# A change to a kernel

A Trainium2 kernel in raw Bass. Each change is traced through the code before it is run; then its result is given, and at the end why.

## The inputs

From the reference program:

~~~python
kernel_name = 'mk_recurrent_d2_jaxref_r8_0e2e03'
~~~

The reference program's inputs, by name, type and shape:

~~~text
L0_attn_x: float32 [32, 256, 128]
L0_attn_Wg_w: float32 [128, 128]
L0_attn_Wg_b: float32 [128]
L0_attn_Wr_w: float32 [128, 128]
L0_attn_Wr_b: float32 [128]
L0_attn_Wk_w: float32 [128, 128]
L0_attn_Wk_b: float32 [128]
L0_attn_Wv_w: float32 [128, 128]
L0_attn_Wv_b: float32 [128]
L0_attn_Wo_w: float32 [128, 128]
L0_attn_Wo_b: float32 [128]
L0_attn_mg: float32 [128]
L0_attn_mr: float32 [128]
L0_attn_mk: float32 [128]
L0_attn_mv: float32 [128]
L0_attn_w: float32 [16, 8]
L0_attn_u: float32 [16, 8]
L0_ffn_W1: float32 [8, 128, 512]
L0_ffn_b1: float32 [8, 512]
L0_ffn_W2: float32 [8, 512, 128]
L0_ffn_b2: float32 [8, 128]
L1_attn_Wqkv: float32 [384, 128]
L1_attn_Wproj: float32 [128, 128]
L1_attn_bproj: float32 [128]
L1_ffn_gate_w: float32 [8, 128]
L1_ffn_gate_b: float32 [8]
L1_ffn_w1: float32 [8, 128, 128]
L1_ffn_b1: float32 [8, 128]
L1_ffn_w2: float32 [8, 128, 128]
L1_ffn_b2: float32 [8, 128]
L1_ffn_w3: float32 [8, 128, 128]
L1_ffn_b3: float32 [8, 128]
~~~

## The kernel

This version passes the check below. Parts that the changes do not touch are left out, as marked.

~~~python
import concourse.bass as bass
from concourse import mybir
from contextlib import ExitStack
P = 128
TB = 4
NT = TB * P
SEQ = 256
NSEQ = NT // SEQ
H, HD = 16, 8
E = 8
FF = 512
FC = FF // P
EPS = 1e-5
C_MIX = 0
C_BR, C_BK, C_BV, C_U, C_W = 4, 5, 6, 7, 8
C_LB1 = 9
C_LB2 = C_LB1 + E
C_BG = C_LB2 + E
NCOL = C_BG + 1
PE_AV = (0, 2)
G_, R_, K_, V_ = 0, 1, 2, 3
MIXED = (R_, G_)
RW = P + 1
NU = 6
class Signal:
    def __init__(self, sem, per, start=0):
        self.sem, self.per, self.start = sem, per, start
    def at(self, i, n):
        return i * self.per + (n + self.start)
class Chain:
    def __init__(self, eng, sem):
        self.eng, self.sem, self.base, self.n, self.i, self.per, self.first = eng, sem, 0, 0, 0, 0, 0
    def enter(self, i, per, start=0):
        self.base += self.n
        self.first = start * per
        self.i, self.per, self.n = i, per, 0
    def leave(self, blocks):
        assert self.n == self.per, f"chain: {self.n} steps, not {self.per}"
        self.base += blocks * self.per
        self.i, self.per, self.n, self.first = 0, 0, 0, 0
    def add(self, ins):
        ins.then_inc(self.sem, 1)
        self.n += 1
        return ins
    def link(self, ins):
        self.add(ins)
        self.eng.wait_ge(self.sem, self.i * self.per + (self.base + self.n - self.first))
def two_layers(nc, x, w4, wo, w1b, w2, wqkv, wproj, gate, l1, l2, l3, cols, rows, b2, b3, consts, out):
    fp = mybir.dt.float32
    i32 = mybir.dt.int32
    ALU = mybir.AluOpType
    ACT = mybir.ActivationFunctionType
    X = mybir.AxisListType.X
    ntok = x.shape[0]
    NTILE = ntok // P
    NB = ntok // NT
    NTL = -(-(NTILE + E - 1) // NU) * NU
    NONE = 1 << 24
    WB = FF + FC
    xs = nc.dram_tensor("xs", [NTL * P, RW], fp).ap()
    gs = nc.dram_tensor("gs", [ntok, P], fp).ap()
    ctx = ExitStack()
    with ctx:
        def sb(name, shape, dt=fp):
            return ctx.enter_context(nc.sbuf_tensor(name, shape, dt))
        def bank(name):
            return ctx.enter_context(nc.psum_tensor(name, [P, 512], fp))
        def sem(name):
            return ctx.enter_context(nc.semaphore(name))
        def signal(name, per=1, start=0):
            return Signal(sem(name), per, start)
        x_all = sb("x_all", [P, NTILE, P])
# ... lines 73 to 95 left out
        gateb_bc = rows_sb[:, 2 * P:2 * P + E]
# ... lines 97 to 103 left out
        center = sb("center", [P, P])
# ... lines 105 to 109 left out
        WORK = 16384
        work = sb("work", [P, WORK])
        used = [0]
        def part(n):
            used[0] += n
            assert used[0] <= WORK
            return work[:, used[0] - n:used[0]]
        def lay(ap, pat, **kw):
            return ap.rearrange(pat, **kw)
        banks = [bank(f"bank{n}") for n in range(8)]
# ... lines 120 to 137 left out
        th = [part(NT) for _ in range(2)]
# ... lines 139 to 141 left out
        v1, kv, acc, wkv, rw, sq, o, oT = (part(NT) for _ in range(8))
# ... lines 143 to 155 left out
        prod = part(H * H * HD)
        av = [part(H * H * HD) for _ in range(2)]
        S = [part(H * H) for _ in range(2)]
        A = [part(H * H) for _ in range(2)]
        mx = [part(H) for _ in range(2)]
        den, rden = part(TB * H), part(TB * H)
        red = part(P)
        o1, oT1, th1, gy = (part(NT) for _ in range(4))
        y = [part(NT) for _ in range(2)]
        ysc = [part(NT) for _ in range(2)]
        h1s = [part(NT) for _ in range(2)]
        gw = [lay(part(TB * E), "p (j e) -> p j e", j=TB) for _ in range(5)]
        cw_ = [lay(part(TB * E), "p (j e) -> p j e", j=TB) for _ in range(2)]
        sm = [part(TB) for _ in range(4)]
        nmr_all, hbp = part(NTILE), part(P)
# ... lines 171 to 178 left out
        dve_own, act_own = sem("dve_own"), sem("act_own")
# ... lines 180 to 194 left out
        a_rw = signal("a_rw")
        a_th = signal("a_th")
        a_c = signal("a_c")
# ... lines 198 to 201 left out
        a_oTp = signal("a_oTp")
        a_oT = signal("a_oT")
# ... lines 204 to 222 left out
        b_lgs = signal("b_lgs")
        b_ex = signal("b_ex")
        b_cw = signal("b_cw")
# ... lines 226 to 234 left out
        b_av = signal("b_av", TB)
        b_avp = signal("b_avp", max(1, len(PE_AV)))
        b_avr = signal("b_avr", max(1, TB - len(PE_AV)))
        b_of = signal("b_of", TB)
        b_oTp = signal("b_oTp")
# ... lines 240 to 252 left out
        def hid(n, e, edge=False):
            if n == 1:
                return 1 if edge else 2 * e
            return 2 * e + 3 - edge
        def tiles(i):
            return bass.ds(i * TB, TB)
        def tile_of(i, j):
            return bass.ds(i * TB + j, 1)
        def col(n):
            return cols_sb[:, n:n + 1]
        def byt(ap):
            return ap.rearrange("p (j d) -> p j d", j=TB)
        def byseq(ap):
            return ap.rearrange("p (b t) -> p b t", b=NSEQ)
        def av_summed(t):
            pe = [u for u in range(TB) if u in PE_AV]
            no = [u for u in range(TB) if u not in PE_AV]
            return (b_avp, pe.index(t) + 1) if t in pe else (b_avr, no.index(t) + 1)
        block = ctx.enter_context(nc.Block())
        NX = 4
        CH = NTILE // NX
# ... lines 274 to 276 left out
        NI = NTL // NU
        W_ALL, WB_ALL, WE_ALL = 16 * 8, 16 * 7, 16 * 3
# ... lines 279 to 320 left out
        def _(pool):
# ... lines 322 to 324 left out
            nc.gpsimd.memset(fill, 0.0)
            nc.gpsimd.iota(tid[:, :], pattern=[[P, NTILE]], base=0, channel_multiplier=1).then_inc(tid_ready, 1)
            nc.gpsimd.drain()
            nc.gpsimd.memset(fill[:, :, P:RW].bitcast(i32), NONE).then_inc(fill_ready, 1)
            pool.wait_ge(fill_done, 16 * (NTL // 9))
            def scatter(n, p):
                pool.wait_ge(a_xn.sem, a_xn.at(n, 1))
                pool.sem_inc(pool_turn, 1)
                for j in range(TB):
                    nc.gpsimd.indirect_dma_start(xs, bass.IndirectOffsetOnAxis(idx[p][:, j:j + 1], 0), xnrow[p][:, j, :], None).then_inc(a_scat[p], 16)
            def add_bias(n):
                pool.wait_ge(a_se.sem, a_se.at(n, 1))
                nc.gpsimd.tensor_tensor(s_all[:, tiles(n), :], s_all[:, tiles(n), :], bo_bc.unsqueeze(1).to_broadcast([P, TB, P]), ALU.add).then_inc(a_bo.sem, 1)
            def differences(n, p, first=False):
                pool.wait_ge(a_xnT.sem, a_xnT.at(n, 1))
                if not first:
                    pool.wait_ge(a_mix.sem, a_mix.at(n, 0))
                nc.gpsimd.tensor_tensor(byseq(diff), xnT[p][:, :, 1:SEQ + 1], xnT[p][:, :, 0:SEQ], ALU.subtract).then_inc(a_d.sem, 1)
            scatter(0, 0)
            differences(0, 0, first=True)
            scatter(1, 1)
            differences(1, 1)
            scatter(2, 0)
            differences(2, 0)
            scatter(3, 1)
# ... lines 350 to 358 left out
            with pool.Fori(0, NI) as i:
                for u in range(NU):
                    pool.wait_ge(e_g.sem, e_g.at(i * NU + u, 1))
                    pool.sem_inc(pool_turn, 1)
                    nc.gpsimd.indirect_dma_start(gs, bass.IndirectOffsetOnAxis(xsb[u][:, P:RW].bitcast(i32), 0), gout[u], None,
                                                 bounds_check=ntok - 1, oob_is_err=False).then_inc(e_sc[u], 16)
            for c in range(NX):
                pool.wait_ge(sg_ready, c + 1)
                c_ = slice(c * CH, (c + 1) * CH)
                nc.gpsimd.tensor_tensor(x_all[:, c_, :], x_all[:, c_, :], s_all[:, c_, :], ALU.add).then_inc(x1_ready, 1)
            def weigh_v(i, t, first):
                pool.wait_ge(b_a.sem, b_a.at(i, t + 1))
                s_, n = av_summed((t + 2) % TB)
                if t >= 2:
                    pool.wait_ge(s_.sem, s_.at(i, n))
                elif not first:
                    pool.wait_ge(s_.sem, s_.at(i, n - s_.per))
                a_b = A[t % 2].rearrange("p (h g) -> p g h", h=H).unsqueeze(3).to_broadcast([P, H, H, HD])
                v_b = kvs[:, t, :, HD:2 * HD].unsqueeze(2).to_broadcast([P, H, H, HD])
                nc.gpsimd.tensor_tensor(av[t % 2].rearrange("p (g h d) -> p g h d", g=H, h=H), a_b, v_b, ALU.mult).then_inc(b_av.sem, 1)
            def add_expert(i, p, e):
                if e == 0:
                    pool.wait_ge(b_yi.sem, b_yi.at(i, 1))
                else:
                    pool.wait_ge(b_ya.sem, b_ya.at(i, e))
                pool.wait_ge(b_ys.sem, b_ys.at(i, e + 1))
                nc.gpsimd.tensor_tensor(y[p], y[p], ysc[e % 2], ALU.add).then_inc(b_ya.sem, 1)
            def add_x(i):
                pool.wait_ge(b_sp.sem, b_sp.at(i, 1))
                nc.gpsimd.tensor_tensor(byt(sp1), byt(sp1), hbp.unsqueeze(1).to_broadcast([P, TB, P]), ALU.add).then_inc(b_sb.sem, 1)
                pool.wait_ge(b_sb.sem, b_sb.at(i, 1))
                pool.wait_ge(b_gy.sem, b_gy.at(i, 1))
                nc.gpsimd.tensor_tensor(fin, sp1, gy, ALU.mult).then_inc(b_fin.sem, 1)
                pool.wait_ge(b_fin.sem, b_fin.at(i, 1))
                pool.wait_ge(out_done, i * 16 + 16)
                nc.gpsimd.tensor_tensor(obuf[:, :, :], byt(fin), x_all[:, tiles(i), :], ALU.add).then_inc(b_out.sem, 1)
            def layer1(i, p, first=False):
                if not first:
                    add_expert(i - 1, 1 - p, 7)
                weigh_v(i, 0, first)
                add_expert(i, p, 0)
                for t in range(1, TB):
                    add_expert(i, p, 2 * t - 1)
                    weigh_v(i, t, first)
                    add_expert(i, p, 2 * t)
                if not first:
                    add_x(i - 1)
# ... lines 406 to 413 left out
        def _(act):
# ... lines 415 to 423 left out
            av_(rstd_all[:, :], mv_all[:, :, 1], ACT.Sqrt, bias=eps1[:, 0:1]).then_inc(sd_ready, 1)
            def copy_xnT(n, p):
                act.wait_ge(a_xT.sem, a_xT.at(n, 1))
                tp = banks[0][:, :].rearrange("p (b t) -> p b t", b=NSEQ)
                av_(xnT[p][:, :, 1:SEQ + 1], tp, ACT.Copy)
                av_(xnT[p][:, :, 0:1], tp[:, :, SEQ - 1:SEQ], ACT.Copy).then_inc(a_xnT.sem, 1)
            def values0(n):
                act.wait_ge(a_proj.sem, a_proj.at(n, 1))
                av_(v1, banks[1][:, :], ACT.Identity, bias=col(C_BV)).then_inc(a_v.sem, 1)
            def gate0(n, p):
                act.wait_ge(a_proj.sem, a_proj.at(n, 4))
                av_(th[p], banks[4][:, :], ACT.Tanh, bias=hbg[:, :], scale=0.5).then_inc(a_th.sem, 1)
            def out0(n):
                act.wait_ge(a_s.sem, a_s.at(n, 1))
                av_(s_all[:, tiles(n), :], byt(banks[6][:, :]), ACT.Copy).then_inc(a_se.sem, 1)
            def block0(i, p, first=False, left=3):
                act.wait_ge(a_c.sem, a_c.at(i, 1))
                av_(sq, banks[5][:, :], ACT.Square).then_inc(a_sq.sem, 1)
                if left >= 2:
                    copy_xnT(i + 2, p)
                act.wait_ge(a_vs.sem, a_vs.at(i, 1))
                av_(sd, vs, ACT.Sqrt, bias=eps1[:, 1:2], scale=4.0 / HD).then_inc(a_sd.sem, 1)
                if left >= 1:
                    values0(i + 1)
                if not first:
                    out0(i - 1)
                if left >= 1:
                    gate0(i + 1, 1 - p)
# ... lines 452 to 463 left out
            def rows_T(k, b):
                act.wait_ge(e_T.sem, e_T.at(k, 1))
                av_(xsT[b], banks[0][:, b * P:(b + 1) * P], ACT.Copy).then_inc(e_xs.sem, 1)
            def tile0(k, u, first=False, last=False):
                b = u % 2
                act.wait_ge(e_h.sem, e_h.at(k, 1))
# ... lines 470 to 489 left out
            av_(rstd_all[:, :], mv_all[:, :, 1], ACT.Sqrt, bias=eps1[:, 0:1]).then_inc(sd2_ready, 1)
            def normalise1(i, first=False):
                if not first:
                    act.wait_ge(b_xT.sem, b_xT.at(i, 0))
                for j in range(TB):
                    t = tile_of(i, j)
                    r = av_(xn1[:, j, :], x_all[:, t, :], ACT.Identity, scale=rstd_all[:, t], bias=nmr_all[:, t])
                r.then_inc(b_xn.sem, 1)
            def copy_sp(i):
                act.wait_ge(b_s.sem, b_s.at(i, 1))
                act.wait_ge(b_fin.sem, b_fin.at(i, 0))
                av_(sp1, banks[3][:, :], ACT.Copy, scale=0.5).then_inc(b_sp.sem, 1)
            def relu_hidden(i, n, e, edge=False):
                k = hid(n, e, edge)
                act.wait_ge(b_h.sem, b_h.at(i, k))
                av_((h1s, h2s)[n - 1][e % 2][:, :], banks[4 + k % 2][:, :], ACT.Relu,
                    bias=col((C_LB1, C_LB2)[n - 1] + e)).then_inc(b_hs.sem, 1)
            def weigh_expert(i, p, e):
                act.wait_ge(b_y.sem, b_y.at(i, e + 1))
                act.wait_ge(b_ya.sem, b_ya.at(i, e - 1))
                for j in range(TB):
                    r = av_(ysc[e % 2][:, j * P:(j + 1) * P], banks[6][:, j * P:(j + 1) * P], ACT.Copy, scale=cw_[p][:, j, e:e + 1])
                r.then_inc(b_ys.sem, 1)
            def hidden_step(i, e, last=False):
                if e < E - 1:
                    relu_hidden(i, 1, e + 1)
                elif not last:
                    relu_hidden(i + 1, 1, 0)
                relu_hidden(i, 2, e, last)
            def expert_step(i, p, e, first=False, last=False):
                hidden_step(i, e, last)
                if e:
                    weigh_expert(i, p, e - 1)
                elif not first:
                    weigh_expert(i - 1, 1 - p, E - 1)
            def exps(i, t):
                act.wait_ge(b_sc.sem, b_sc.at(i, t + 1))
                av_(A[t % 2], S[t % 2], ACT.Exp, scale=0.125).then_inc(b_a.sem, 1)
            def copy_kv(i, t, first):
                act.wait_ge(b_qkvp.sem, b_qkvp.at(i, t + 1))
                if not first:
                    act.wait_ge(b_av.sem, b_av.at(i, t + 1 - TB))
                av_(kvs[:, t], banks[1 + t % 2][:, 0:3 * P].rearrange("p (h c) -> p h c", h=H)[:, :, HD:3 * HD], ACT.Copy).then_inc(b_kv.sem, 1)
            def copy_xT(i, p):
                act.wait_ge(b_xT.sem, b_xT.at(i, 1))
                av_(xT[p], banks[0][:, :], ACT.Copy).then_inc(b_xq.sem, 1)
            def copy_oT(i):
                act.wait_ge(b_oTp.sem, b_oTp.at(i, 1))
                av_(oT1, banks[0][:, :], ACT.Copy).then_inc(b_oT.sem, 1)
            def tanh1(i, p):
                act.wait_ge(b_ya.sem, b_ya.at(i, E))
                av_(th1, y[p], ACT.Tanh, scale=0.5).then_inc(b_th.sem, 1)
            def start_y(i, p):
                act.wait_ge(b_y0.sem, b_y0.at(i, 1))
                av_(y[p], banks[3][:, :], ACT.Copy).then_inc(b_yi.sem, 1)
            def copy_wT(i):
                act.wait_ge(b_cwTp.sem, b_cwTp.at(i, 1))
                av_(wT[:, :], banks[3][0:E, :], ACT.Copy).then_inc(b_cwT.sem, 1)
            def exp_gate(i):
                act.wait_ge(b_lgs.sem, b_lgs.at(i, 1))
                av_(gw[1], gw[0], ACT.Exp).then_inc(b_ex.sem, 1)
            def layer1(i, p, first=False, last=False):
                copy_kv(i, 1, first)
                expert_step(i, p, 0, first)
                hidden_step(i, 1)
                copy_wT(i)
                weigh_expert(i, p, 0)
                exps(i, 0)
                start_y(i, p)
                copy_kv(i, 2, first)
                expert_step(i, p, 2)
                if not first:
                    tanh1(i - 1, 1 - p)
                    copy_oT(i - 1)
                if not last:
                    normalise1(i + 1)
                exps(i, 1)
                expert_step(i, p, 3)
                copy_kv(i, 3, first)
                if not last:
                    copy_xT(i + 1, 1 - p)
                expert_step(i, p, 4)
                exps(i, 2)
                if not first:
                    copy_sp(i - 1)
                expert_step(i, p, 5)
                if not last:
                    copy_kv(i + 1, 0, False)
                    exp_gate(i + 1)
                expert_step(i, p, 6)
                exps(i, 3)
                expert_step(i, p, 7, last=last)
# ... lines 582 to 597 left out
        def _(dve):
# ... lines 599 to 605 left out
            def stats(c):
                with dve.Fori(c * CH // 8, (c + 1) * CH // 8) as i:
                    for j in range(8):
                        t = bass.ds(i * 8 + j, 1)
                        v.bn_stats(st_all[:, t, :], x_all[:, t, :])
# ... lines 611 to 640 left out
            def last_biases0():
                link(v.tensor_tensor(b2p[:, :, :], b2_bc[:, 0:E, :], b2_bc[:, 1:E + 1, :], ALU.add))
                link(v.tensor_scalar(b2p[:, :, :], b2p[:, :, :], 0.5, None, ALU.mult))
            def routing():
# ... lines 645 to 659 left out
                full = [P, NTILE, E]
                v.tensor_tensor(oh3, iota.unsqueeze(1).to_broadcast(full), c_0.unsqueeze(2).to_broadcast(full), ALU.is_equal).then_inc(onehot_ready, 1)
                weights0()
                dve.wait_ge(counts_done, 1)
# ... lines 664 to 687 left out
            def rows0(n, p, before):
                if before is not None:
                    dve.wait_ge(a_scat[p], before * (16 * TB))
                    dve.wait_ge(a_xT.sem, a_xT.at(n - 1, 0))
                link(v.tensor_copy(idx[p], pos_i[:, tiles(n)]))
                v.tensor_copy(xnrow[p][:, :, P:RW].bitcast(i32), tid[:, tiles(n)].unsqueeze(2))
                for j in range(TB):
                    t = tile_of(n, j)
                    last = v.tensor_scalar(xnrow[p][:, j, 0:P], x_all[:, t, :], mv_all[:, t, 0], rstd_all[:, t], ALU.subtract, ALU.mult)
                last.then_inc(a_xn.sem, 1)
            def kv0(n):
                dve.wait_ge(a_v.sem, a_v.at(n, 1))
                dve.wait_ge(a_proj.sem, a_proj.at(n, 2))
                link(v.scalar_tensor_tensor(kv, banks[2][:, :], col(C_BK), v1, ALU.add, ALU.mult))
            def wkv0(n):
                for b in range(NSEQ):
                    s_ = slice(b * SEQ, (b + 1) * SEQ)
                    last = v.tensor_tensor_scan(acc[:, s_], decay[:, :], kv[:, s_], 0.0, ALU.mult, ALU.add)
                link(last)
                link(v.scalar_tensor_tensor(wkv, kv, col(C_U), acc, ALU.mult, ALU.add))
                dve.wait_ge(a_proj.sem, a_proj.at(n, 3))
                v.scalar_tensor_tensor(rw, banks[3][:, :], col(C_BR), wkv, ALU.add, ALU.mult).then_inc(a_rw.sem, 1)
            def mix0(n, p):
                dve.wait_ge(a_d.sem, a_d.at(n, 1))
                for m in MIXED:
                    last = v.scalar_tensor_tensor(byseq(mix[m][p]), byseq(diff), col(C_MIX + m), xnT[p][:, :, 0:SEQ], ALU.mult, ALU.add)
                last.then_inc(a_mix.sem, 1)
            def block0(i, p, before, first=False, left=3):
                dve.wait_ge(a_sq.sem, a_sq.at(i, 1))
                v.tensor_reduce(vs, sq.rearrange("p (h d) -> p h d", d=HD), X, ALU.add).then_inc(a_vs.sem, 1)
                if left >= 3:
                    rows0(i + 3, 1 - p, before)
                dve.wait_ge(a_sd.sem, a_sd.at(i, 1))
                link(v.reciprocal(rh, sd))
                v.tensor_tensor(o.rearrange("p (h d) -> p h d", d=HD), banks[5][:, :].rearrange("p (h d) -> p h d", d=HD),
                                rh.unsqueeze(2).to_broadcast([P, TB * H, HD]), ALU.mult).then_inc(a_o.sem, 1)
                if left >= 1:
                    kv0(i + 1)
                    wkv0(i + 1)
                if left >= 2:
                    dve.wait_ge(a_proj.sem, a_proj.at(i, 4))
                    mix0(i + 2, p)
                dve.wait_ge(a_oTp.sem, a_oTp.at(i, 1))
                dve.wait_ge(a_th.sem, a_th.at(i, 1))
                v.scalar_tensor_tensor(oT, th[p], 1.0, banks[7][:, :], ALU.add, ALU.mult).then_inc(a_oT.sem, 1)
            dve.wait_ge(tid_ready, 1)
            rows0(0, 0, None)
            rows0(1, 1, None)
            mix0(0, 0)
            mix0(1, 1)
            last_biases0()
            rows0(2, 0, 1)
            kv0(0)
            wkv0(0)
            block0(0, 0, 1, first=True)
            with dve.Fori(0, (NB - 4) // 2) as r:
                own.enter(r, 2 * 5)
                for p in (1, 0):
# ... lines 746 to 749 left out
            def class_weights(k, b):
                c = dve.value_load(tcls[0:1, bass.ds(k, 1)], min_val=0, max_val=E - 1)
                v.tensor_copy(wc[b], w1x[:, bass.ds(c, 2), :]).then_inc(e_wc.sem, 1)
            def outputs0(k, b):
                c = dve.value_load(tcls[0:1, bass.ds(k, 1)], min_val=0, max_val=E - 1)
                dve.wait_ge(e_y.sem, e_y.at(k, 1))
                v.scalar_tensor_tensor(ye[b].unsqueeze(1), banks[6 + b][:, 0:P].unsqueeze(1), 0.5, b2p[:, bass.ds(c, 1), :], ALU.mult, ALU.add).then_inc(e_yv.sem, 1)
            def silu0(k, u):
                b = u % 2
                dve.wait_ge(e_th.sem, e_th.at(k, 1))
                v.scalar_tensor_tensor(gout[u], the[b], 1.0, ye[b], ALU.add, ALU.mult).then_inc(e_g.sem, 1)
            def tile0(k, u, first=False, copy=True):
                b = u % 2
                dve.wait_ge(e_h.sem, e_h.at(k, 2))
# ... lines 764 to 771 left out
                    class_weights(k + 2, b)
                if not first:
                    silu0(k - 1, (u - 1) % NU)
            dve.wait_ge(we_in, WE_ALL)
            dve.wait_ge(a_se.sem, a_se.at(NB, 0))
            for p in range(2):
                dve.wait_ge(a_scat[p], NB // 2 * 16 * TB)
# ... lines 779 to 801 left out
            link(v.reciprocal(rstd_all[:, :], rstd_all[:, :]))
            v.tensor_scalar(hbp[:, :], bp_bc, 0.5, None, ALU.mult)
            v.scalar_tensor_tensor(nmr_all[:, :], mv_all[:, :, 0], -1.0, rstd_all[:, :], ALU.mult, ALU.mult).then_inc(norm_ready, 1)
            def scores(i, t):
                dve.wait_ge(b_kv.sem, b_kv.at(i, t + 1))
                q_b = banks[1 + t % 2][:, 0:3 * P].rearrange("p (h c) -> p h c", h=H)[:, :, 0:HD].unsqueeze(2).to_broadcast([P, H, H, HD])
                k_b = kvs[:, t, :, 0:HD].unsqueeze(1).to_broadcast([P, H, H, HD])
                v.tensor_tensor(prod.rearrange("p (h g d) -> p h g d", h=H, g=H), q_b, k_b, ALU.mult).then_inc(b_qk.sem, 1)
                dve.wait_ge(b_qk.sem, b_qk.at(i, t + 1))
                s3 = S[t % 2].rearrange("p (h g) -> p h g", h=H)
                link(v.tensor_reduce(S[t % 2], prod.rearrange("p (s d) -> p s d", d=HD), X, ALU.add))
                link(v.tensor_reduce(mx[t % 2], s3, X, ALU.max))
                v.tensor_tensor(s3, s3, mx[t % 2].unsqueeze(2).to_broadcast([P, H, H]), ALU.subtract).then_inc(b_sc.sem, 1)
            def denominators(i, t):
                dve.wait_ge(b_a.sem, b_a.at(i, t + 1))
                t_ = slice(t * H, (t + 1) * H)
                link(v.tensor_reduce(den[:, t_], A[t % 2].rearrange("p (h g) -> p h g", h=H), X, ALU.add))
                link(v.reciprocal(rden[:, t_], den[:, t_]))
            def heads_out(i, t):
                s_, n = av_summed(t)
                if t in PE_AV:
                    dve.wait_ge(s_.sem, s_.at(i, n))
                    src = banks[7][:, t * P:(t + 1) * P]
                else:
                    dve.wait_ge(b_av.sem, b_av.at(i, t + 1))
                    v.tensor_reduce(red, av[t % 2].rearrange("p (g o) -> p o g", g=H), X, ALU.add).then_inc(b_avr.sem, 1)
                    dve.wait_ge(s_.sem, s_.at(i, n))
                    src = red
                v.tensor_tensor(o1[:, t * P:(t + 1) * P].rearrange("p (h d) -> p h d", d=HD), src.rearrange("p (h d) -> p h d", d=HD),
                                rden[:, t * H:(t + 1) * H].unsqueeze(2).to_broadcast([P, H, HD]), ALU.mult).then_inc(b_of.sem, 1)
            lg, ex, pr, oh, sc = gw
            m_, r_, z_, z2 = sm
            rv = rev.unsqueeze(1).to_broadcast([P, TB, E])
            def b_(a):
                return a.unsqueeze(2).to_broadcast([P, TB, E])
            def logits(i):
                dve.wait_ge(b_lg.sem, b_lg.at(i, 1))
                link(v.tensor_tensor(lg, banks[0][:, 0:TB * E].rearrange("p (j e) -> p j e", j=TB),
                                     gateb_bc.unsqueeze(1).to_broadcast([P, TB, E]), ALU.add))
                link(v.tensor_reduce(m_, lg, X, ALU.max))
                v.tensor_tensor(lg, lg, b_(m_), ALU.subtract).then_inc(b_lgs.sem, 1)
            def routed(i, p, first=False):
                dve.wait_ge(b_ex.sem, b_ex.at(i, 1))
                link(v.tensor_reduce(z_, ex, X, ALU.add))
                link(v.reciprocal(z2, z_))
                link(v.tensor_tensor(pr, ex, b_(z2), ALU.mult))
                link(v.tensor_reduce(m_, pr, X, ALU.max))
                link(v.tensor_tensor(oh, pr, b_(m_), ALU.is_equal))
                link(v.tensor_tensor(sc, oh, rv, ALU.mult))
                link(v.tensor_reduce(r_, sc, X, ALU.max))
                link(v.tensor_tensor(oh, rv, b_(r_), ALU.is_equal))
                link(v.scalar_tensor_tensor(ex, oh, -2.0, pr, ALU.mult, ALU.add))
                link(v.tensor_reduce(m_, ex, X, ALU.max))
                link(v.tensor_tensor(lg, ex, b_(m_), ALU.is_equal))
                link(v.tensor_tensor(sc, lg, rv, ALU.mult))
                link(v.tensor_reduce(r_, sc, X, ALU.max))
                link(v.tensor_tensor(lg, rv, b_(r_), ALU.is_equal))
                if not first:
                    dve.wait_ge(b_ys.sem, b_ys.at(i, -E))
                link(v.tensor_tensor(oh, oh, b_(pr[:, :, 0]), ALU.mult))
                link(v.tensor_tensor(lg, lg, b_(pr[:, :, 1]), ALU.mult))
                v.tensor_tensor(cw_[p], oh, lg, ALU.add).then_inc(b_cw.sem, 1)
            def gated(i, p):
                dve.wait_ge(b_th.sem, b_th.at(i, 1))
                dve.wait_ge(b_fin.sem, b_fin.at(i, 0))
                v.scalar_tensor_tensor(gy, th1, 1.0, y[p], ALU.add, ALU.mult).then_inc(b_gy.sem, 1)
            def layer1(i, p, first=False, last=False):
                if not first:
                    heads_out(i - 1, 2)
                scores(i, 0)
                if not first:
                    denominators(i - 1, 3)
                    heads_out(i - 1, 3)
                scores(i, 1)
                denominators(i, 0)
                if not first:
                    gated(i - 1, 1 - p)
                    dve.wait_ge(b_oTp.sem, b_oTp.at(i - 1, 1))
                heads_out(i, 0)
                scores(i, 2)
                denominators(i, 1)
                if not last:
                    logits(i + 1)
                heads_out(i, 1)
                scores(i, 3)
                denominators(i, 2)
                if not last:
                    routed(i + 1, 1 - p, first)
            logits(0)
            routed(0, 0, True)
            layer1(0, 0, first=True)
            with dve.Fori(0, (NB - 2) // 2) as r:
                own.enter(r, 2 * (16 + 2 + 4 * TB))
                layer1(r * 2 + 1, 1)
                layer1(r * 2 + 2, 0)
            own.leave((NB - 2) // 2)
            layer1(NB - 1, 1, last=True)
            heads_out(NB - 1, 2)
            denominators(NB - 1, 3)
            heads_out(NB - 1, 3)
            gated(NB - 1, 1)
        @block.tensor
        def _(pe):
            mm = nc.tensor.matmul
            def tr(src, done, dst=0):
                for j in range(TB):
                    last = nc.tensor.transpose(banks[dst][:, j * P:(j + 1) * P], src[:, j, :], ident[:, :])
                last.then_inc(done.sem, 1)
            def token_major(dst, src, rhs, done):
                for j in range(TB):
                    last = mm(dst[:, j * P:(j + 1) * P], src[:, j * P:(j + 1) * P], rhs, start=True, stop=True)
                last.then_inc(done.sem, 1)
            pe.wait_ge(w_in, W_ALL)
            pe.wait_ge(onehot_ready, 1)
            mm(banks[1][:, :], below[:, :], onehot, start=True, stop=True)
            mm(banks[2][:, :], ones[:, 0:P], onehot, start=True, stop=True).then_inc(counts_done, 1)
            def rows_T0(n, p):
                pe.wait_ge(a_xn.sem, a_xn.at(n, 1))
                tr(xnrow[p][:, :, 0:P], a_xT)
            def project0(n, p, first=False):
                pe.wait_ge(a_xnT.sem, a_xnT.at(n, 1))
                for m, b in ((V_, 1), (K_, 2), (R_, 3), (G_, 4)):
                    dst = banks[b][:, :].rearrange("p (b t) -> p b t", b=NSEQ)
                    if m == G_ and not first:
                        pe.wait_ge(a_th.sem, a_th.at(n, 0))
                    if m in MIXED:
                        pe.wait_ge(a_mix.sem, a_mix.at(n, 1))
                        mm(dst, w4_sb[:, m, :], byseq(mix[m][p]), start=True, stop=True).then_inc(a_proj.sem, 1)
                    else:
                        mm(dst, wm[:, m, 0, :], xnT[p][:, :, 1:SEQ + 1], start=True, stop=False)
                        mm(dst, wm[:, m, 1, :], xnT[p][:, :, 0:SEQ], start=False, stop=True).then_inc(a_proj.sem, 1)
            def out_w0(n):
                pe.wait_ge(a_oT.sem, a_oT.at(n, 1))
                pe.wait_ge(a_se.sem, a_se.at(n, 0))
                token_major(banks[6], oT, wo_sb[:, :], a_s)
            def block0(i, p, first=False, left=3):
                pe.wait_ge(a_rw.sem, a_rw.at(i, 1))
                token_major(banks[5], rw, center[:, :], a_c)
                if left >= 2:
                    pe.wait_ge(a_xnT.sem, a_xnT.at(i + 1, 1))
                    rows_T0(i + 2, p)
                if not first:
                    out_w0(i - 1)
                if left >= 1:
                    project0(i + 1, 1 - p)
                pe.wait_ge(a_o.sem, a_o.at(i, 1))
                tr(byt(o), a_oTp, 7)
# ... lines 949 to 961 left out
            def rows_T1(k, ku, loads):
                pe.wait_ge(e_ld[ku], loads * 16)
                b = ku % 2
                nc.tensor.transpose(banks[0][:, b * P:(b + 1) * P], xsb[ku][:, 0:P], ident[:, :]).then_inc(e_T.sem, 1)
            def hidden0(k, ku):
                b = ku % 2
                pe.wait_ge(e_xs.sem, e_xs.at(k, 1))
                pe.wait_ge(e_wc.sem, e_wc.at(k, 1))
                for e in range(2):
                    for c in range(FC):
                        last = mm(banks[2 + 2 * b + e][:, c * P:(c + 1) * P], wc[b][:, e, c * P:(c + 1) * P], xsT[b], start=True, stop=True)
                    last.then_inc(e_h.sem, 1)
# ... lines 974 to 984 left out
            pe.wait_ge(we_in, WE_ALL)
            def tile0(k, u, loads, left=2):
                if left >= 1:
                    hidden0(k + 1, (u + 1) % NU)
                if left >= 2:
                    rows_T1(k + 2, (u + 2) % NU, loads + (u + 2) // NU)
                out0(k, u)
# ... lines 992 to 1000 left out
            for u in range(NU):
                tile0(NTL - NU + u, u, NI, NU - 1 - u)
            def hidden1(i, p, n, e, edge=False):
                k = hid(n, e, edge)
                pe.wait_ge(b_hs.sem, b_hs.at(i, k - 2))
                mm(banks[4 + k % 2][:, :], l_sb[n - 1][:, e, :], xT[p] if n == 1 else h1s[e % 2], start=True, stop=True).then_inc(b_h.sem, 1)
            def out1(i, e, last=False):
                pe.wait_ge(b_hs.sem, b_hs.at(i, hid(2, e, last)))
                pe.wait_ge(b_ys.sem, b_ys.at(i, e))
                token_major(banks[6], h2s[e % 2], l_sb[2][:, e, :], b_y)
            def hidden_step(i, p, e, last=False):
                if e < E - 1:
                    hidden1(i, p, 1, e + 1)
                elif not last:
                    hidden1(i + 1, 1 - p, 1, 0)
                hidden1(i, p, 2, e, last)
            def expert_step(i, p, e, first=False, last=False):
                hidden_step(i, p, e, last)
                if e:
                    out1(i, e - 1)
                elif not first:
                    out1(i - 1, E - 1)
            def qkv1(i, p, t, first=False):
                if not first:
                    pe.wait_ge(b_qk.sem, b_qk.at(i, t - 1))
                mm(banks[1 + t % 2][:, 0:3 * P], xT[p][:, t * P:(t + 1) * P], wqkv_sb[:, :], start=True, stop=True).then_inc(b_qkvp.sem, 1)
            def gate1(i, p):
                pe.wait_ge(b_xq.sem, b_xq.at(i, 1))
                for j in range(TB):
                    last = mm(banks[0][:, j * E:(j + 1) * E], xT[p][:, j * P:(j + 1) * P], gate_sb[:, :], start=True, stop=True)
                last.then_inc(b_lg.sem, 1)
            def next_T(i):
                pe.wait_ge(b_xn.sem, b_xn.at(i, 1))
                tr(xn1, b_xT)
# ... lines 1035 to 1043 left out
            def heads_T(i):
                pe.wait_ge(b_of.sem, b_of.at(i + 1, 0))
                tr(byt(o1), b_oTp)
            def project(i):
                pe.wait_ge(b_oT.sem, b_oT.at(i, 1))
                token_major(banks[3], oT1, wproj_sb[:, :], b_s)
            def weights_T(i, p):
                pe.wait_ge(b_cw.sem, b_cw.at(i, 1))
                for j in range(TB):
                    r = nc.tensor.transpose(banks[3][0:E, j * P:(j + 1) * P], cw_[p][:, j, :], ident[:, :])
                r.then_inc(b_cwTp.sem, 1)
            def biases(i):
                pe.wait_ge(b_cwT.sem, b_cwT.at(i, 1))
                token_major(banks[3], wT, b3_sb[:, :], b_y0)
            def layer1(i, p, first=False, last=False):
                qkv1(i, p, 1, first)
                expert_step(i, p, 0, first)
                if not first:
                    sum_heads(i - 1, 3)
                hidden_step(i, p, 1)
                weights_T(i, p)
                out1(i, 0)
                qkv1(i, p, 2)
                biases(i)
                expert_step(i, p, 2)
                if not first:
                    heads_T(i - 1)
                sum_heads(i, 0, first)
                expert_step(i, p, 3)
                qkv1(i, p, 3)
                if not last:
                    if not first:
                        pe.wait_ge(b_oT.sem, b_oT.at(i - 1, 1))
                    next_T(i + 1)
                expert_step(i, p, 4)
                if not last:
                    gate1(i + 1, 1 - p)
                sum_heads(i, 1)
                if not first:
                    project(i - 1)
                expert_step(i, p, 5)
                if not last:
                    qkv1(i + 1, 1 - p, 0)
                expert_step(i, p, 6)
                sum_heads(i, 2)
                expert_step(i, p, 7, last=last)
# ... lines 1090 to 1103 left out
def kernel(**inputs):
# ... lines 1105 to 1138 left out
    args = [nc.dram_tensor("in_" + n, v.shape, _mybir.dt.from_np(v.dtype), kind="ExternalInput").ap() for n, v in arrays.items()]
    out = nc.dram_tensor("out_0", arrays["x"].shape, _mybir.dt.float32, kind="ExternalOutput").ap()
# ... lines 1141 to 1144 left out
~~~

## The check

Each version is built for the chip and then run in the instruction-level simulator with its race detector on. The run must end, and the outputs must be finite and agree with the reference within bounds. A version can fail by a data race, a semaphore race, a deadlock, NaN or inf, wrong values, a read of memory that it has not written, or a refusal by the build. The simulator fills memory that was never written with NaN and refuses most reads of bytes that still belong to an earlier tile.

## Change 1, to the kernel above

~~~diff
--- before.py
+++ after.py
@@ -41,10 +41,9 @@
     def add(self, ins):
         ins.then_inc(self.sem, 1)
         self.n += 1
-        return ins
+        return self.i * self.per + (self.base + self.n - self.first)
     def link(self, ins):
-        self.add(ins)
-        self.eng.wait_ge(self.sem, self.i * self.per + (self.base + self.n - self.first))
+        self.eng.wait_ge(self.sem, self.add(ins))
 def two_layers(nc, x, w4, wo, w1b, w2, wqkv, wproj, gate, l1, l2, l3, cols, rows, b2, b3, consts, out):
     fp = mybir.dt.float32
     i32 = mybir.dt.int32
@@ -164,7 +163,8 @@
         y = [part(NT) for _ in range(2)]
         ysc = [part(NT) for _ in range(2)]
         h1s = [part(NT) for _ in range(2)]
-        gw = [lay(part(TB * E), "p (j e) -> p j e", j=TB) for _ in range(5)]
+        gw = [lay(part(TB * E), "p (j e) -> p j e", j=TB) for _ in range(6)]
+        p01 = lay(part(TB * 2), "p (j e) -> p j e", j=TB)
         cw_ = [lay(part(TB * E), "p (j e) -> p j e", j=TB) for _ in range(2)]
         sm = [part(TB) for _ in range(4)]
         nmr_all, hbp = part(NTILE), part(P)
@@ -340,10 +340,10 @@
                 if not first:
                     pool.wait_ge(a_mix.sem, a_mix.at(n, 0))
                 nc.gpsimd.tensor_tensor(byseq(diff), xnT[p][:, :, 1:SEQ + 1], xnT[p][:, :, 0:SEQ], ALU.subtract).then_inc(a_d.sem, 1)
+            differences(0, 0, first=True)
             scatter(0, 0)
-            differences(0, 0, first=True)
+            differences(1, 1)
             scatter(1, 1)
-            differences(1, 1)
             scatter(2, 0)
             differences(2, 0)
             scatter(3, 1)
@@ -437,10 +437,10 @@
                 act.wait_ge(a_s.sem, a_s.at(n, 1))
                 av_(s_all[:, tiles(n), :], byt(banks[6][:, :]), ACT.Copy).then_inc(a_se.sem, 1)
             def block0(i, p, first=False, left=3):
+                if left >= 2:
+                    copy_xnT(i + 2, p)
                 act.wait_ge(a_c.sem, a_c.at(i, 1))
                 av_(sq, banks[5][:, :], ACT.Square).then_inc(a_sq.sem, 1)
-                if left >= 2:
-                    copy_xnT(i + 2, p)
                 act.wait_ge(a_vs.sem, a_vs.at(i, 1))
                 av_(sd, vs, ACT.Sqrt, bias=eps1[:, 1:2], scale=4.0 / HD).then_inc(a_sd.sem, 1)
                 if left >= 1:
@@ -724,21 +724,20 @@
                 if left >= 1:
                     kv0(i + 1)
                     wkv0(i + 1)
+                dve.wait_ge(a_oTp.sem, a_oTp.at(i, 1))
+                dve.wait_ge(a_th.sem, a_th.at(i, 1))
+                v.scalar_tensor_tensor(oT, th[p], 1.0, banks[7][:, :], ALU.add, ALU.mult).then_inc(a_oT.sem, 1)
                 if left >= 2:
                     dve.wait_ge(a_proj.sem, a_proj.at(i, 4))
                     mix0(i + 2, p)
-                dve.wait_ge(a_oTp.sem, a_oTp.at(i, 1))
-                dve.wait_ge(a_th.sem, a_th.at(i, 1))
-                v.scalar_tensor_tensor(oT, th[p], 1.0, banks[7][:, :], ALU.add, ALU.mult).then_inc(a_oT.sem, 1)
             dve.wait_ge(tid_ready, 1)
             rows0(0, 0, None)
             rows0(1, 1, None)
             mix0(0, 0)
-            mix0(1, 1)
-            last_biases0()
             rows0(2, 0, 1)
             kv0(0)
             wkv0(0)
+            mix0(1, 1)
             block0(0, 0, 1, first=True)
             with dve.Fori(0, (NB - 4) // 2) as r:
                 own.enter(r, 2 * 5)
@@ -772,6 +771,7 @@
                     class_weights(k + 2, b)
                 if not first:
                     silu0(k - 1, (u - 1) % NU)
+            last_biases0()
             dve.wait_ge(we_in, WE_ALL)
             dve.wait_ge(a_se.sem, a_se.at(NB, 0))
             for p in range(2):
@@ -802,102 +802,204 @@
             link(v.reciprocal(rstd_all[:, :], rstd_all[:, :]))
             v.tensor_scalar(hbp[:, :], bp_bc, 0.5, None, ALU.mult)
             v.scalar_tensor_tensor(nmr_all[:, :], mv_all[:, :, 0], -1.0, rstd_all[:, :], ALU.mult, ALU.mult).then_inc(norm_ready, 1)
-            def scores(i, t):
+            own_at = {}
+            def product(i, t):
                 dve.wait_ge(b_kv.sem, b_kv.at(i, t + 1))
                 q_b = banks[1 + t % 2][:, 0:3 * P].rearrange("p (h c) -> p h c", h=H)[:, :, 0:HD].unsqueeze(2).to_broadcast([P, H, H, HD])
                 k_b = kvs[:, t, :, 0:HD].unsqueeze(1).to_broadcast([P, H, H, HD])
                 v.tensor_tensor(prod.rearrange("p (h g d) -> p h g d", h=H, g=H), q_b, k_b, ALU.mult).then_inc(b_qk.sem, 1)
+            def scores(i, t):
                 dve.wait_ge(b_qk.sem, b_qk.at(i, t + 1))
+                own_at["scores"] = own.add(v.tensor_reduce(S[t % 2], prod.rearrange("p (s d) -> p s d", d=HD), X, ALU.add))
+            def maxima(i, t):
+                dve.wait_ge(dve_own, own_at["scores"])
+                own_at["maxima"] = own.add(v.tensor_reduce(mx[t % 2], S[t % 2].rearrange("p (h g) -> p h g", h=H), X, ALU.max))
+            def less_maxima(i, t):
+                dve.wait_ge(dve_own, own_at["maxima"])
                 s3 = S[t % 2].rearrange("p (h g) -> p h g", h=H)
-                link(v.tensor_reduce(S[t % 2], prod.rearrange("p (s d) -> p s d", d=HD), X, ALU.add))
-                link(v.tensor_reduce(mx[t % 2], s3, X, ALU.max))
                 v.tensor_tensor(s3, s3, mx[t % 2].unsqueeze(2).to_broadcast([P, H, H]), ALU.subtract).then_inc(b_sc.sem, 1)
             def denominators(i, t):
                 dve.wait_ge(b_a.sem, b_a.at(i, t + 1))
-                t_ = slice(t * H, (t + 1) * H)
-                link(v.tensor_reduce(den[:, t_], A[t % 2].rearrange("p (h g) -> p h g", h=H), X, ALU.add))
-                link(v.reciprocal(rden[:, t_], den[:, t_]))
+                own_at["den"] = own.add(v.tensor_reduce(den[:, t * H:(t + 1) * H], A[t % 2].rearrange("p (h g) -> p h g", h=H), X, ALU.add))
+            def inverses(i, t):
+                dve.wait_ge(dve_own, own_at["den"])
+                own_at["rden"] = own.add(v.reciprocal(rden[:, t * H:(t + 1) * H], den[:, t * H:(t + 1) * H]))
+            def sum_av(i, t):
+                if t not in PE_AV:
+                    dve.wait_ge(b_av.sem, b_av.at(i, t + 1))
+                    v.tensor_reduce(red, av[t % 2].rearrange("p (g o) -> p o g", g=H), X, ALU.add).then_inc(b_avr.sem, 1)
             def heads_out(i, t):
                 s_, n = av_summed(t)
-                if t in PE_AV:
-                    dve.wait_ge(s_.sem, s_.at(i, n))
-                    src = banks[7][:, t * P:(t + 1) * P]
-                else:
-                    dve.wait_ge(b_av.sem, b_av.at(i, t + 1))
-                    v.tensor_reduce(red, av[t % 2].rearrange("p (g o) -> p o g", g=H), X, ALU.add).then_inc(b_avr.sem, 1)
-                    dve.wait_ge(s_.sem, s_.at(i, n))
-                    src = red
+                dve.wait_ge(s_.sem, s_.at(i, n))
+                src = banks[7][:, t * P:(t + 1) * P] if t in PE_AV else red
                 v.tensor_tensor(o1[:, t * P:(t + 1) * P].rearrange("p (h d) -> p h d", d=HD), src.rearrange("p (h d) -> p h d", d=HD),
                                 rden[:, t * H:(t + 1) * H].unsqueeze(2).to_broadcast([P, H, HD]), ALU.mult).then_inc(b_of.sem, 1)
-            lg, ex, pr, oh, sc = gw
+            lg, ex, first_, second, low, eq = gw
             m_, r_, z_, z2 = sm
             rv = rev.unsqueeze(1).to_broadcast([P, TB, E])
             def b_(a):
                 return a.unsqueeze(2).to_broadcast([P, TB, E])
             def logits(i):
                 dve.wait_ge(b_lg.sem, b_lg.at(i, 1))
-                link(v.tensor_tensor(lg, banks[0][:, 0:TB * E].rearrange("p (j e) -> p j e", j=TB),
-                                     gateb_bc.unsqueeze(1).to_broadcast([P, TB, E]), ALU.add))
-                link(v.tensor_reduce(m_, lg, X, ALU.max))
+                own_at["lg"] = own.add(v.tensor_tensor(lg, banks[0][:, 0:TB * E].rearrange("p (j e) -> p j e", j=TB),
+                                                       gateb_bc.unsqueeze(1).to_broadcast([P, TB, E]), ALU.add))
+            def max_logit():
+                dve.wait_ge(dve_own, own_at["lg"])
+                own_at["m"] = own.add(v.tensor_reduce(m_, lg, X, ALU.max))
+            def less_max_logit():
+                dve.wait_ge(dve_own, own_at["m"])
                 v.tensor_tensor(lg, lg, b_(m_), ALU.subtract).then_inc(b_lgs.sem, 1)
-            def routed(i, p, first=False):
+            def first_1(i):
+                dve.wait_ge(b_lgs.sem, b_lgs.at(i, 1))
+                own_at["f1"] = own.add(v.scalar_tensor_tensor(eq, lg, 0.0, rv, ALU.is_equal, ALU.mult))
+            def first_2():
+                dve.wait_ge(dve_own, own_at["f1"])
+                own_at["f2"] = own.add(v.tensor_reduce(r_, eq, X, ALU.max))
+            def first_3():
+                dve.wait_ge(dve_own, own_at["f2"])
+                own_at["f3"] = own.add(v.tensor_tensor(first_, rv, b_(r_), ALU.is_equal))
+            def second_1(i):
+                dve.wait_ge(dve_own, own_at["f3"])
                 dve.wait_ge(b_ex.sem, b_ex.at(i, 1))
-                link(v.tensor_reduce(z_, ex, X, ALU.add))
-                link(v.reciprocal(z2, z_))
-                link(v.tensor_tensor(pr, ex, b_(z2), ALU.mult))
-                link(v.tensor_reduce(m_, pr, X, ALU.max))
-                link(v.tensor_tensor(oh, pr, b_(m_), ALU.is_equal))
-                link(v.tensor_tensor(sc, oh, rv, ALU.mult))
-                link(v.tensor_reduce(r_, sc, X, ALU.max))
-                link(v.tensor_tensor(oh, rv, b_(r_), ALU.is_equal))
-                link(v.scalar_tensor_tensor(ex, oh, -2.0, pr, ALU.mult, ALU.add))
-                link(v.tensor_reduce(m_, ex, X, ALU.max))
-                link(v.tensor_tensor(lg, ex, b_(m_), ALU.is_equal))
-                link(v.tensor_tensor(sc, lg, rv, ALU.mult))
-                link(v.tensor_reduce(r_, sc, X, ALU.max))
-                link(v.tensor_tensor(lg, rv, b_(r_), ALU.is_equal))
+                own_at["s1"] = own.add(v.scalar_tensor_tensor(low, first_, -2.0, ex, ALU.mult, ALU.add))
+            def second_2():
+                dve.wait_ge(dve_own, own_at["s1"])
+                own_at["s2"] = own.add(v.tensor_reduce(m_, low, X, ALU.max))
+            def second_3():
+                dve.wait_ge(dve_own, own_at["s2"])
+                own_at["s3"] = own.add(v.tensor_tensor(eq, low, b_(m_), ALU.is_equal))
+            def second_4():
+                dve.wait_ge(dve_own, own_at["s3"])
+                own_at["s4"] = own.add(v.tensor_tensor(eq, eq, rv, ALU.mult))
+            def second_5():
+                dve.wait_ge(dve_own, own_at["s4"])
+                own_at["s5"] = own.add(v.tensor_reduce(r_, eq, X, ALU.max))
+            def second_6():
+                dve.wait_ge(dve_own, own_at["s5"])
+                own_at["s6"] = own.add(v.tensor_tensor(second, rv, b_(r_), ALU.is_equal))
+            def exp_sum():
+                own_at["z"] = own.add(v.tensor_reduce(z_, ex, X, ALU.add))
+            def inverse_exp_sum():
+                dve.wait_ge(dve_own, own_at["z"])
+                own_at["z2"] = own.add(v.reciprocal(z2, z_))
+            def probabilities():
+                dve.wait_ge(dve_own, own_at["z2"])
+                own_at["p01"] = own.add(v.tensor_tensor(p01, ex[:, :, 0:2], z2.unsqueeze(2).to_broadcast([P, TB, 2]), ALU.mult))
+            def first_weight():
+                dve.wait_ge(dve_own, own_at["p01"])
+                v.tensor_tensor(first_, first_, b_(p01[:, :, 0]), ALU.mult)
+            def second_weight():
+                dve.wait_ge(dve_own, own_at["s6"])
+                own_at["w"] = own.add(v.tensor_tensor(second, second, b_(p01[:, :, 1]), ALU.mult))
+            def expert_weights(i, p, first=False):
                 if not first:
                     dve.wait_ge(b_ys.sem, b_ys.at(i, -E))
-                link(v.tensor_tensor(oh, oh, b_(pr[:, :, 0]), ALU.mult))
-                link(v.tensor_tensor(lg, lg, b_(pr[:, :, 1]), ALU.mult))
-                v.tensor_tensor(cw_[p], oh, lg, ALU.add).then_inc(b_cw.sem, 1)
+                dve.wait_ge(dve_own, own_at["w"])
+                v.tensor_tensor(cw_[p], first_, second, ALU.add).then_inc(b_cw.sem, 1)
             def gated(i, p):
                 dve.wait_ge(b_th.sem, b_th.at(i, 1))
                 dve.wait_ge(b_fin.sem, b_fin.at(i, 0))
                 v.scalar_tensor_tensor(gy, th1, 1.0, y[p], ALU.add, ALU.mult).then_inc(b_gy.sem, 1)
+            def route(i, p, first=False):
+                first_1(i)
+                first_2()
+                first_3()
+                second_1(i)
+                exp_sum()
+                second_2()
+                inverse_exp_sum()
+                second_3()
+                probabilities()
+                second_4()
+                first_weight()
+                second_5()
+                second_6()
+                second_weight()
+                expert_weights(i, p, first)
             def layer1(i, p, first=False, last=False):
                 if not first:
+                    sum_av(i - 1, 2)
                     heads_out(i - 1, 2)
+                product(i, 0)
+                if not first:
+                    denominators(i - 1, 3)
                 scores(i, 0)
                 if not first:
-                    denominators(i - 1, 3)
+                    inverses(i - 1, 3)
+                maxima(i, 0)
+                less_maxima(i, 0)
+                if not first:
+                    sum_av(i - 1, 3)
                     heads_out(i - 1, 3)
+                product(i, 1)
+                denominators(i, 0)
                 scores(i, 1)
-                denominators(i, 0)
+                inverses(i, 0)
+                maxima(i, 1)
+                less_maxima(i, 1)
+                if not first:
+                    dve.wait_ge(b_oTp.sem, b_oTp.at(i - 1, 1))
+                sum_av(i, 0)
+                heads_out(i, 0)
+                product(i, 2)
+                denominators(i, 1)
+                scores(i, 2)
+                inverses(i, 1)
+                maxima(i, 2)
                 if not first:
                     gated(i - 1, 1 - p)
-                    dve.wait_ge(b_oTp.sem, b_oTp.at(i - 1, 1))
-                heads_out(i, 0)
-                scores(i, 2)
-                denominators(i, 1)
+                less_maxima(i, 2)
+                sum_av(i, 1)
                 if not last:
                     logits(i + 1)
                 heads_out(i, 1)
+                if not last:
+                    max_logit()
+                product(i, 3)
+                if not last:
+                    less_max_logit()
+                denominators(i, 2)
                 scores(i, 3)
-                denominators(i, 2)
-                if not last:
-                    routed(i + 1, 1 - p, first)
+                if not last:
+                    first_1(i + 1)
+                maxima(i, 3)
+                if not last:
+                    first_2()
+                less_maxima(i, 3)
+                if not last:
+                    first_3()
+                inverses(i, 2)
+                if not last:
+                    second_1(i + 1)
+                    exp_sum()
+                    second_2()
+                    inverse_exp_sum()
+                    second_3()
+                    probabilities()
+                    second_4()
+                    first_weight()
+                    second_5()
+                    second_6()
+                    second_weight()
+                    expert_weights(i + 1, 1 - p, first)
             logits(0)
-            routed(0, 0, True)
+            max_logit()
+            less_max_logit()
+            route(0, 0, True)
             layer1(0, 0, first=True)
             with dve.Fori(0, (NB - 2) // 2) as r:
-                own.enter(r, 2 * (16 + 2 + 4 * TB))
+                own.enter(r, 2 * (4 * TB + 15))
                 layer1(r * 2 + 1, 1)
                 layer1(r * 2 + 2, 0)
             own.leave((NB - 2) // 2)
             layer1(NB - 1, 1, last=True)
+            sum_av(NB - 1, 2)
+            denominators(NB - 1, 3)
+            dve.wait_ge(dve_own, own_at["rden"])
             heads_out(NB - 1, 2)
-            denominators(NB - 1, 3)
+            inverses(NB - 1, 3)
+            sum_av(NB - 1, 3)
+            dve.wait_ge(dve_own, own_at["rden"])
             heads_out(NB - 1, 3)
             gated(NB - 1, 1)
         @block.tensor
@@ -935,11 +1037,11 @@
                 pe.wait_ge(a_se.sem, a_se.at(n, 0))
                 token_major(banks[6], oT, wo_sb[:, :], a_s)
             def block0(i, p, first=False, left=3):
-                pe.wait_ge(a_rw.sem, a_rw.at(i, 1))
-                token_major(banks[5], rw, center[:, :], a_c)
                 if left >= 2:
                     pe.wait_ge(a_xnT.sem, a_xnT.at(i + 1, 1))
                     rows_T0(i + 2, p)
+                pe.wait_ge(a_rw.sem, a_rw.at(i, 1))
+                token_major(banks[5], rw, center[:, :], a_c)
                 if not first:
                     out_w0(i - 1)
                 if left >= 1:
~~~

### Trace

**1. Hunks in order.**
- `Chain.add` returns the count; `link` waits on it. Touches the own-engine chain semaphores.
- `gw` grows to six buffers; new `p01` of [P, TB*2]. 40 more words of `work`.
- Pool prologue: `differences` precedes `scatter` for n = 0 and 1. Touches `diff`, `a_d`, `a_scat`, `pool_turn`.
- ACT `block0`: `copy_xnT(i+2, p)` first. Touches `xnT[p]`, bank 0.
- DVE `block0`: `oT` before `mix0(i+2, p)`. In the prologue `mix0(1,1)` comes after `wkv0(0)`.
- `last_biases0()` moves to just before `we_in`. Touches `b2p`.
- DVE layer 1: links split into steps named in `own_at`, interleaved. Routing rewritten with `first_, second, low, eq, p01`.
- PE `block0`: `rows_T0(i+2)` before the `a_rw` wait.

**2. Chain counts.** `add` increments n, then returns `i*per + base + n - first`, the value `link` used to wait on. The loop declares `own.enter(r, 2 * (4 * TB + 15))`. One layer adds scores 4, maxima 4, den 4, rden 4 = 16. Routing adds lg, m, f1-f3, s1-s6, z, z2, p01, w = 15. That is 31 per layer and 62 per trip, so the assertion in `leave` holds. Does any `own_at` value cross a trip? Within `layer1` each name is set before it is used, and the tail reads `rden` from the last layer. No stale expression survives.

**3. Space and names.** 40 words are 160 bytes per partition against `assert used[0] <= WORK`. The total cannot be formed, because several allocations are left out. Growth is small. `first_`, `second`, `low`, `eq` and `p01` are each written before being read.

**4. Pool prologue.** `differences(0)` needs `a_xnT` 1, which comes from `rows0(0)`, the PE transpose and the ACT copy; none needs a scatter. `differences(1)` needs `a_mix` 1 from `mix0(0)`, placed before `rows0(2,0,1)` on DVE. `rows0(2)` waits `a_scat[0]` at 64; `scatter(0)` sits right after `differences(0)`. `differences(2)` needs `a_mix` 2 from `mix0(1)`, behind `kv0(0)` and `wkv0(0)`. Those need `a_proj` 3, whose mixed matmul waits `a_mix.at(0,1)` = 1, already given. `mix0(1)` still precedes `block0(0)`, so `project0(1)` can run. The PE and ACT prologues are left out; no printed line closes a cycle.

**5. Early `xnT` overwrite.** Can `copy_xnT(i+2,p)` overwrite `xnT[p]` while block i's data are being read? It waits `a_xT.at(i+2,1)`, posted by `rows_T0(i+2)`. On PE that follows `project0(i)`, issued in block i-1, and the Trainium skill's TensorE page says matmuls complete in program order. `project0(i)` itself waited `a_mix.at(i,1)`, so `mix0(i)` is over, and that waited `a_d.at(i,1)`, so the difference is over. All three readers are covered without `a_c`. Bank 0 is guarded by `a_xnT.at(i+1,1)` before the transpose.

**6. Layer-0 progress.** PE block i first needs `a_xn` of i+2, given by DVE block i-1 after `a_sq(i-1)`, which rests on PE block i-1. For i = 0 it is `rows0(2)`. ACT block i then waits for that transpose only. DVE's `oT(i)` waits `a_oTp(i)`; PE must first pass `project0(i+1)`, which needs `mix0(i+1)` from DVE block i-1. `mix0(i+2)` is not needed before `oT(i)`. `gate0(i+1)` overwrites `th[1-p]` after `a_proj`, behind `out_w0(i-1)` which waited `a_oT(i-1)`. Bank 7's next transpose waits `a_o(i+1)`, after `oT(i)` on DVE.

**7. `last_biases0`.** Is `b2p` still written before `outputs0` reads it? The call stands at the level of `dve.wait_ge(we_in, WE_ALL)`, after the definition of `tile0` but before the tile calls. Both operations link, so the writes are complete. The chain accepts two links outside a loop at any place.

**8. Scores and denominators.** `maxima` waits scores, `less_maxima` waits maxima, and `scores` waits `b_qk`. S[0] for t=2 is rewritten after `denominators(i,0)` waited `b_a`, so `exps(i,0)` has read it. S[1] for t=3 follows `denominators(i,1)`; S[1] for t=1 follows `denominators(i-1,3)`. A[0] for `exps(i,2)` waits `b_sc` 3, behind `heads_out(i,0)`, whose PE sum needed `weigh_v(i,0)`, and behind `inverses(i,0)`. A[1] for `exps(i,3)` is behind `sum_av(i,1)` and `inverses(i,1)`. `exps(i,1)` is behind `sum_av(i-1,3)`.

**9. Does `heads_out` read `rden` with no wait?** For (i-1,3), `inverses` is followed by `maxima` and by `less_maxima`, which waits the later maxima count; in one in-order chain that includes rden. Cases (i,0) and (i,1) are covered likewise by `less_maxima(i,1)` and `less_maxima(i,2)`. For (i,2), `second_2` waits s1, added after rden. In the last layer no routing runs, but the tail has `dve.wait_ge(dve_own, own_at["rden"])` before both reads. Covered.

**10. Routing order.** `first_1` waits `b_lgs`; `lg` is then only read, by DVE and by `exp_gate`. `second_1` waits f3 and `b_ex`, which covers `exp_sum`. `low` is ready at s1, `m_` at s2, `eq` at s3-s4, `r_` at s5, `second` at s6. `first_2` has finished with `eq` before `second_3` rewrites it, and `first_3` with `r_` before `second_5`. `first_weight` overwrites `first_` after s1 was waited. It has no increment: is its result safe in `expert_weights`? Three DVE operations stand behind it, and the wait is on w, the last of them; `second_6` and `second_weight` each started only after their predecessor completed. The later completion covers it on the strict-FIFO queue. The next `exp_gate` writes `ex` after the next `b_lgs`, behind p01.

**11. Routing values.** `lg` minus its own maximum is exactly 0 at the maximum, so `eq` marks it times `rev`, as the former equality on `pr` did. `-2 + ex` puts the chosen entry at -1 or below all others. Scaling by the positive `1/z` does not alter ranking, beyond rounding-level ties. `p01` is `ex*z2` for entries 0 and 1, the same product formerly taken from `pr`. The scalar operand and broadcasts have shape [P,TB,E], legal on DVE.

**12. Layer-1 progress.** `denominators(i,0)` now precedes `scores(i,1)`: `exps(i,0)` needs `b_cw(i)`, `b_y(i,1)` and `add_expert(i-1,6)`, none of which needs `scores(i,1)`. `denominators(i,2)` needs `exps(i,2)`, fed by `less_maxima(i,2)`. ACT reaches `exp_gate(i+1)` before `exps(i,3)`; `less_max_logit` is issued well before. `second_1` follows `less_maxima(i,3)`. `gated(i-1)` needs `tanh1`, which precedes `exps(i,1)` on ACT, and `add_x(i-2)` from Pool's earlier layer. `weigh_v(i,3)` waits `sum_av(i,1)`, issued without later needs. `sum_heads` is left out, but its product and readers keep their order: bank 7 for t=2 comes behind `b_sc` 3, after `heads_out(i,0)`. `red` is next written by `sum_av(i,3)`, after its reader.

**13. Weighing.** No fault was found. The riskiest new access is the early `copy_xnT` write, closed by `pe.wait_ge(a_mix.sem, a_mix.at(n, 1))` in `project0` ahead of the transpose. Next is the unfenced `first_weight`, closed by the wait on `own_at["w"]`. What remains unseen is the `work` total and the layer-0 prologues. The version is expected to pass.

Verdict before the run: it passes the check (chance of passing: 87 in 100).

### Result

The version passed the check.

## Why change 1 passed

A near version failed with a data race:

~~~text
RaceCondition: Single-core race (core 0)
READ(work) without proper synchronization with prior op WRITE(work) which is DVE instruction #1753, but this READ is only synchronized with DVE instructions through #1752.
Prior Instruction I-4761 : DVE Reciprocal wait:S[dve_own]>=620 out=[dt.float32@work_set+9856:[[16384, 128], [1, 16]]] in=[dt.float32@work_set+9792:[[16384, 128], [1, 16]]]  update:S[dve_own]++1
Current Instruction I-4765 : DVE TensorTensor wait:S[b_avp]>=32 out=[dt.float32@work_set+10272:[[16384, 128], [1, 128]]] in=[dt.float32@bank7_set+256:[[512, 128], [1, 128]], dt.float32@work_set+9856:[[16384, 128], [1, 16], [0, 8]]] op=AluOpType.mult  update:S[b_of]++1
~~~

From that version to this one:

~~~diff
--- before.py
+++ after.py
@@ -996,4 +996,5 @@
             sum_av(NB - 1, 2)
             denominators(NB - 1, 3)
+            dve.wait_ge(dve_own, own_at["rden"])
             heads_out(NB - 1, 2)
             inverses(NB - 1, 3)
~~~

The weakest place is the tail. Inside a layer, routing covers `inverses(i, 2)`: `second_1` adds a later count, and `second_2` waits for it. The last layer runs no routing, so without the added line nothing between its `inverses(i, 2)` and `heads_out(NB - 1, 2)` waits for that reciprocal. `denominators(NB - 1, 3)` waits only on `b_a`, and `heads_out(NB - 1, 2)` only on `b_avp`. The line `dve.wait_ge(dve_own, own_at["rden"])` between them closes this, because `own_at["rden"]` still holds the t = 2 count there.

The near version lacks exactly that line. Its message names the pair: a Reciprocal waiting `dve_own` >= 620, and a TensorTensor that reads `work_set+9856` with `bank7_set+256`, which is 2 * P. After den at 620 come scores 621, maxima 622 and rden 623. The read was ordered only through #1752 (likely `less_maxima`, reached through `b_sc` and `b_a`), one short of the reciprocal.

In the first kernel, `link(v.reciprocal(...))` waited at once. The rule comes from the message and from the Trainium skill's VectorE page: program order alone does not make a same-engine read-after-write safe. That page also measured that one intervening DVE operation removes the stale read, and `denominators(NB - 1, 3)` stands between, so harm from the near version on a chip is unclear and not run.

The trace in hindsight. The forecast was right. Step 9 decided it: it saw that "In the last layer no routing runs" and named the tail wait that the near version lacks. Recounted, 16 + 15 = 31 and 62 per trip hold, as do 40 words and 160 bytes. No step that carries the verdict is false, but two details are. Step 6 says that PE block i first needs `a_xn` of i+2, while its first wait is `a_xnT.at(i + 1, 1)`, which ACT gives in block i-1, so no cycle follows. Step 11 gives the scalar operand and broadcasts the shape [P,TB,E], while the scalars of `first_1` and `second_1` are the immediates 0.0 and -2.0 and `probabilities` broadcasts `z2` to [P,TB,2]. Step 4 (PE and ACT prologues), step 7 (the tile calls) and step 12 (`sum_heads`) rested partly on left-out lines. The pass settles those doubts and the `work` total for the simulator and build only. Step 13 ranked `copy_xnT` and `first_weight` above the tail read that actually broke in the near version.

To carry over. When a wait after each DVE operation is split into later waits that rely on following work, check every branch and tail where that work is absent: each read needs a wait that reaches its producer's count or a later one, or an explicit drain.
